# A change to a kernel

A Trainium2 kernel in raw Bass. Each change is traced through the code before it is run; then its result is given, and at the end why.

## The inputs

From the reference program:

~~~python
kernel_name = 'mk_flamingo_gated_d2_seqx_r4_99f862'
~~~

The reference program's inputs, by name, type and shape:

~~~text
x: float32 [4, 512, 512]
ctx_2048: float32 [4, 512, 512]
g_xattn: float32 [2]
g_ffn: float32 [2]
L0_ffn_w_gate: float32 [512, 8]
L0_ffn_wi_0: float32 [8, 512, 256]
L0_ffn_wi_1: float32 [8, 512, 256]
L0_ffn_wo: float32 [8, 256, 512]
L1_xattn_decay: float32 []
L1_xattn_W_in: float32 [512, 512]
L1_xattn_b_in: float32 [512]
L1_xattn_W_out: float32 [512, 512]
L1_xattn_b_out: float32 [512]
L1_xattn_gamma: float32 [512]
L1_xattn_beta: float32 [512]
L1_ffn_Wr: float32 [512, 64]
L1_ffn_router_bias: float32 [64]
L1_ffn_Wg: float32 [64, 512, 128]
L1_ffn_Wu: float32 [64, 512, 128]
L1_ffn_Wd: float32 [64, 128, 512]
L1_ffn_Sg: float32 [2, 512, 512]
L1_ffn_Su: float32 [2, 512, 512]
L1_ffn_Sd: float32 [2, 512, 512]
~~~

## The kernel

This version passes the check below. Parts that the changes do not touch are left out, as marked.

~~~python
from contextlib import ExitStack
import concourse.bass as bass
from concourse import mybir
F32 = mybir.dt.float32
F32R = mybir.dt.float32r
BF16 = mybir.dt.bfloat16
I32 = mybir.dt.int32
U32 = mybir.dt.uint32
ALU = mybir.AluOpType
ACT = mybir.ActivationFunctionType
AX = mybir.AxisListType
P = 128
B, SEQ, D = 4, 512, 512
TILES = B * SEQ // P
TPB = SEQ // P
DB = D // P
HEAD = 64
E0, M0 = 8, 256
E1, H1, TOP1, CAP1 = 64, 128, 4, 128
NSH, HSH = 2, 512
LN_EPS = 1e-5
E0_STRIDE = B * SEQ + P
L0_TILES = (B * SEQ * 2 + E0 * (P - 1)) // P
DUMMY_ROW = E0 * E0_STRIDE
TAB0_ROWS = DUMMY_ROW + E0 * P
ZERO_CHUNKS = 2 * E0
W_RING = 12
W_EARLY = 9
X_RING = 8
X_EARLY = 4
# ... lines 31 to 36 stand in the diff
        if alone:
            eng.wait_ge(sem, alone)
        eng.wait_ge(sem, value)
    elif value > 0:
        eng.wait_ge(sem, value)
# ... lines 42 to 45 left out
def valid(*tiles, n=TILES):
    return all(not isinstance(k, int) or 0 <= k < n for k in tiles)
def steps(eng, step, n, ring, lead, tail):
    first, last = max(-(-lead // ring), -(-4 // ring)), (n - lead) // ring
# ... lines 50 to 56 left out
def build(nc, A, out):
    ctx = ExitStack()
    with ctx:
        def sb(name, shape, dt=F32, c=ctx, side=None):
            return c.enter_context(nc.sbuf_tensor(name, shape, dt, side=side))
        bank = [ctx.enter_context(nc.psum_tensor(f"bank{n}", [P, 512], F32)) for n in range(8)]
        x_sb = sb("x_sb", [P, TILES, D])
        ident = sb("ident", [P, P])
        identb = sb("identb", [P, P], BF16)
        onesb = sb("onesb", [P, P], BF16)
        before = sb("before", [P, P], BF16)
        iota_e = sb("iota_e", [P, E1])
        base0 = sb("base0", [P, E0])
# ... lines 70 to 73 left out
        slot0 = sb("slot0", [P, TILES, 2], I32)
        take0 = sb("take0", [P, TILES, 2], I32)
        shared_space = ExitStack()
        summary = sb("summary", [P, B, D], F32, shared_space)
        shared_space.close()
        split_space = sb("split_space", [P, B * D], F32R)
        mstate = sb("mstate", [P, DB, B])
        tinfo = sb("tinfo", [1, L0_TILES, 2], I32)
        bin_col = sb("bin_col", [P, DB])
# ... lines 83 to 88 stand in the diff
        sums1 = nc.dram_tensor("sums1", (B * SEQ, D), F32, kind="Internal").ap()
        out_rows = out.rearrange("b t d -> (b t) d")
        out_begun = ctx.enter_context(nc.semaphore("out_begun"))
        arena0 = ExitStack()
        later = ExitStack()
        with arena0:
            w01 = sb("w01", [P, E0 * DB, 2 * M0], F32, arena0, "right")
# ... lines 96 to 101 stand in the diff
            scattered0 = [ctx.enter_context(nc.semaphore(f"scattered_{n}")) for n in ("even", "odd")]
# ... lines 103 to 105 left out
                T["zeros"] = sb("zeros", [P, XW], F32, held)
                T["chosen"] = sb("chosen", [P, 2, E0], BF16, held)
                T["ccol"] = sb("ccol", [P, 2, TPB], F32, held)
                T["ucol"] = sb("ucol", [P, DB, B], F32, held)
                T["ones"] = sb("ones", [P, E0], F32, held)
                T["win"], T["wout"] = (sb(n, [P, DB, D], F32, held) for n in ("win", "wout"))
# ... lines 112 to 135 left out
def attention(nc, A, T):
    c = ExitStack()
    with c:
        def sb(name, shape, dt=F32):
            return c.enter_context(nc.sbuf_tensor(name, shape, dt))
        def sem(name):
            return c.enter_context(nc.semaphore(name))
        x_sb, bank = T["x_sb"], T["bank"]
        ident, identb, onesb, before = T["ident"], T["identb"], T["onesb"], T["before"]
        gates, iota_e, base0, rowid = T["gates"], T["iota_e"], T["base0"], T["rowid"]
        w01, wo0, s_w0, s_zero1 = T["w01"], T["wo0"], T["s_w0"], T["s_zero1"]
        zeros, chosen = T["zeros"], T["chosen"]
# ... lines 148 to 153 left out
        attn = sb("attn", [P, D])
        numer = sb("numer", [P, D])
        xnT = sb("xnT", [P, DB, P])
# ... lines 157 to 167 left out
        mask = sb("mask", [P, 2, E0], BF16)
        rows = sb("rows", [P, E0])
        junk = sb("junk", [P, 2, E0])
        slotf = sb("slotf", [P, 2])
# ... lines 172 to 193 stand in the diff
        k_hi, k_lo, q_parts = (parts.enter_context(nc.sbuf_tensor(n, [P, 2, 2, D], F32R)) for n in ("k_hi", "k_lo", "q_parts"))
# ... lines 195 to 200 left out
        pm_full, pm_read = sem("pm_full"), sem("pm_read")
# ... lines 202 to 208 stand in the diff
        s_full, p_ready, p_used, qk_done = sem("s_full"), sem("p_ready"), sem("p_used"), sem("qk_done")
        sums_ready, po_read, x1_ready = sem("sums_ready"), sem("po_read"), sem("x1_ready")
        xnT_full, xnT_ready = sem("xnT_full"), sem("xnT_ready")
        lg_full, mask_ready, pos_full, pos_read = sem("lg_full"), sem("mask_ready"), sem("pos_full"), sem("pos_read")
        slot_ready = sem("slot_ready")
        scattered = T["scattered0"]
        pS, pO, pM, pT = bank[0:2], bank[2:6], bank[6], bank[7]
        x_v = A["x"].rearrange("b (t p) d -> p (b t) d", p=P)
        ctx_at = [T["wout"][:, n, :] for n in range(4)] + [ctx_late[:, n, :] for n in range(TILES - 4)]
        c_v = A["ctx_2048"].rearrange("b (t p) d -> p (b t) d", p=P)
        first_rough = (pM, pO[2], pO[3], pT)
        NA = 3
        SMALL = 16 * 4
# ... lines 222 to 228 stand in the diff
            at = A["ctx_2048"].rearrange("b (g h c) d -> (b g) h c d", h=2, c=HEAD)
            src = at[t] if isinstance(t, int) else at[bass.ds(t, 1)].rearrange("o h c d -> h (o c) d")
# ... lines 231 to 238 left out
        def pad(eng, experts_):
            eng.wait_ge(pad_ready, 1)
            for e in experts_:
                first = eng.value_load(padrow[0:1, e:e + 1], min_val=0, max_val=TAB0_ROWS - P)
                eng.dma_start(T["tab0"][bass.ds(first, P), :], zeros[:, 0:D]).then_inc(T["s_padded"], 16)
        @block.sync
        def _(sp):
            sp.dma_start(x_sb[:, 0:NA, :], x_v[:, 0:NA, :]).then_inc(s_xA, 16)
# ... lines 247 to 252 left out
            sp.dma_start(x_sb[:, NA:, :], x_v[:, NA:, :]).then_inc(s_xB, 16)
# ... lines 254 to 261 stand in the diff
            wo0_v = wo0[:].rearrange("p (e b) d -> p e b d", e=E0)
            def pick(t, u):
                return t[u] if isinstance(u, int) else t[bass.ds(u, 1)].rearrange("o r d -> (o r) d")
            def behind(u):
                at = [w01_v[:, u, :, 0:M0], w01_v[:, u, :, M0:2 * M0], wo0_v[:, u]] if isinstance(u, int) else [
                    x.rearrange("p o b m -> p (o b) m") for x in (
                        w01_v[:, bass.ds(u, 1), :, 0:M0], w01_v[:, bass.ds(u, 1), :, M0:2 * M0], wo0_v[:, bass.ds(u, 1)])]
                for x, name in zip(at, ("L0_ffn_wi_0", "L0_ffn_wi_1", "L0_ffn_wo")):
                    sp.dma_start(x, pick(A[name], u).rearrange("(b p) m -> p b m", p=P)).then_inc(s_w0, 16)
                for n in range(2):
                    chunk = t1[u * 2 + n] if isinstance(u, int) else \
                        t1[bass.ds(u * 2 + n, 1)].rearrange("o p r d -> p (o r) d")
                    sp.dma_start(chunk, zeros[:].unsqueeze(1).broadcast_to(
                        [P, E1 * CAP1 // (ZERO_CHUNKS * P), XW])).then_inc(s_zero1, 16)
# ... lines 276 to 282 stand in the diff
                    sp.wait_ge(k_lo_ready, t - 1)
                    load_k(sp, t, n)
                    if n == 0:
# ... lines 286 to 294 stand in the diff
            sp.wait_ge(k_lo_ready, TILES)
            load_context(0)
            sp.wait_ge(qk_done, TILES)
            for n in range(1, 4):
# ... lines 299 to 305 stand in the diff
            nc.gpsimd.memset(onesb[:], 1.0)
            nc.gpsimd.memset(zeros[:], 0.0)
            pool.drain()
# ... lines 309 to 315 stand in the diff
            nc.gpsimd.memset(power[:], -0.5)
            nc.gpsimd.iota(iota_e[:], [[1, E1]], base=0, channel_multiplier=0, allow_small_or_imprecise_dtypes=True)
            nc.gpsimd.iota(base0[:], [[E0_STRIDE, E0]], base=0, channel_multiplier=0,
                           allow_small_or_imprecise_dtypes=True)
            nc.gpsimd.iota(T["base1"][:], [[CAP1, E1]], base=0, channel_multiplier=0,
                           allow_small_or_imprecise_dtypes=True)
# ... lines 322 to 328 stand in the diff
            pool.drain()
# ... lines 330 to 344 left out
            for i in range(-3, TILES + 3):
# ... lines 346 to 351 left out
                if i == TILES + 2:
                    pool.wait_ge(pad_ready, 1)
                    for e in range(6, E0):
                        nc.gpsimd.indirect_dma_start(T["tab0"], bass.IndirectOffsetOnAxis(padrow[:, e:e + 1], 0),
                                                     zeros[:, 0:D], None).then_inc(T["s_padded_too"], 16)
                if valid(i + 2):
                    s = i % 2
                    need(pool, q_split, i + 2)
                    nc.gpsimd.tensor_scalar(q[:], x_sb[:, i + 2, :], ln1[:, s, 0:1], ln1[:, s, 1:2],
                                            ALU.mult, ALU.add).then_inc(q_ready, 1)
                if valid(i + 1):
                    low_half(i + 1, 0)
                if valid(i - 1):
                    pool.wait_ge(po_read, i)
# ... lines 366 to 375 stand in the diff
                    pool.drain()
# ... lines 377 to 396 left out
        @block.tensor
# ... lines 398 to 414 stand in the diff
                    last.then_inc(ctx_summed, 1)
            def counts():
                nc.tensor.matmul(pS[0][:, 0:E0], onesb[:], mask[:, (TILES - 1) % 2, :], start=True, stop=False)
# ... lines 418 to 423 stand in the diff
                last.then_inc(sum_full, 1)
            def context_columns():
                pe.wait_ge(urow_ready, 1)
# ... lines 427 to 432 stand in the diff
                    for part in (k_hi, k_lo):
                        last = nc.tensor.matmul(pS[h][:], part[:, s, h, sb_ * P:sb_ * P + P], q_parts[:, s, h, :],
# ... lines 435 to 455 left out
            def step(i, u, odd):
                s, o = odd, 1 - odd
# ... lines 458 to 466 stand in the diff
                        need(pe, po_read, i - 1)
                        pe.wait_ge(v_loaded[s], u * 32 + 32)
                    for h in range(2):
# ... lines 470 to 473 left out
# ... lines 474 to 486 stand in the diff
                        if b == 0:
                            need(pe, q_split, i + 2)
# ... lines 489 to 501 stand in the diff
# ... lines 502 to 504 left out
                    if b == 2 and valid(i - 2):
                        need(pe, xnT_ready, i - 1)
                        for d in range(DB):
                            last = nc.tensor.matmul(pT[:, 0:E0], xnT[:, d, :], wg[:, d, :],
# ... lines 509 to 516 stand in the diff
            nc.scalar.activation(decay[0:1, 1:2], decay[0:1, 0:1], ACT.Exp, scale=-1.0)
            nc.scalar.activation(gates[:], graw[:], ACT.Tanh).then_inc(gates_ready, 1)
            def step(i, u, odd):
                s, o = odd, 1 - odd
                for b in range(4):
# ... lines 522 to 552 left out
                    if b == 3 and valid(i - 1):
# ... lines 554 to 556 left out
# ... lines 557 to 567 stand in the diff
            def state_weights():
                dve.wait_ge(gates_ready, 1)
                nc.vector.tensor_scalar(decay[0:1, 2:3], decay[0:1, 1:2], 1.0, None, ALU.add)
# ... lines 571 to 578 stand in the diff
# ... lines 579 to 583 left out
                last.then_inc(wsel_ready, 1)
# ... lines 585 to 595 left out
            def choose(k, s):
                dve.drain()
                nc.vector.max_index(i8[:], m8[:], logits[:])
                nc.vector.tensor_copy(row(T["top0"], k), m8[:, 0:2])
                dve.drain()
                nc.vector.tensor_copy(idxf[:], i8[:, 0:2])
                dve.drain()
                for c_ in range(2):
                    nc.vector.tensor_scalar(onehot[:, c_, :], iota_e[:, 0:E0], idxf[:, c_:c_ + 1], None, ALU.is_equal)
                dve.drain()
                nc.vector.tensor_tensor(mask[:, s, :], onehot[:, 0, :], onehot[:, 1, :],
                                        ALU.add).then_inc(mask_ready, 1)
            def place(k, s):
# ... lines 609 to 617 left out
                nc.vector.tensor_copy(row(T["slot0"], k), slotf[:]).then_inc(slot_ready, 1)
            def step(i, u, odd):
                s, o = odd, 1 - odd
                if isinstance(i, int) and i == NA - 3:
# ... lines 622 to 627 stand in the diff
                        rough_max(i + 1, o, m)
                    if m < 3 and valid(i - 1):
                        dve.drain()
                        need(dve, sums_ready, i)
                        cols_ = (slice(0, D // 2), slice(D // 2, 3 * D // 4), slice(3 * D // 4, D))[m]
                        last = nc.vector.reciprocal(attn[:, cols_], attn[:, cols_])
                        if m != 1:
# ... lines 635 to 641 stand in the diff
                        nc.vector.bn_stats(bn[:, 1, :], row(x_sb, i + 3))
                    if m == 4 and cols:
                        a, z = cols[0], cols[-1] + 1
# ... lines 645 to 650 stand in the diff
                            nc.vector.bn_aggr(mv[:, n, :], bn[:, n, :])
                        dve.drain()
# ... lines 653 to 662 stand in the diff
# ... lines 663 to 666 left out
                nc.vector.tensor_copy(padrow[:], padf[:]).then_inc(pad_ready, 1)
                nc.vector.tensor_scalar(nti[:], nti[:], 7, None, ALU.logical_shift_right)
                dve.drain()
                nc.vector.tensor_copy(ntf[:], nti[:])
# ... lines 671 to 684 stand in the diff
                dve.drain()
                nc.vector.scalar_tensor_tensor(trow[:], tskip[:], float(P), trow[:], ALU.mult, ALU.add)
# ... lines 687 to 706 stand in the diff
                dve.drain()
                dve.wait_ge(s_bias, 32)
# ... lines 709 to 716 stand in the diff
        def sb(name, shape, dt=F32):
            return c.enter_context(nc.sbuf_tensor(name, shape, dt))
        def sem(name):
            return c.enter_context(nc.semaphore(name))
        bank, ident, tinfo, w01, wo0 = T["bank"], T["ident"], T["tinfo"], T["w01"], T["wo0"]
# ... lines 722 to 730 left out
# ... lines 731 to 736 stand in the diff
# ... lines 737 to 741 left out
        pX, pH, pI, pY = bank[0:2], bank[2:4], bank[4:6], bank[6:8]
        winT, ucol, mstate, bin_col = T["win"], T["ucol"], T["mstate"], T["bin_col"]
        mrow = T["wout"][0:B, 0, :]
        mrow_full, mrow_ready = sem("m_row_full"), sem("m_row_ready")
        block = c.enter_context(nc.Block(no_gpsimd_drain=True))
# ... lines 747 to 791 left out
        def _(pe):
            def step(i, u, q):
                s, o = q % 2, 1 - q % 2
                if valid(i + 1, n=N):
# ... lines 796 to 798 left out
# ... lines 799 to 804 stand in the diff
                        for part, (x, w) in enumerate(((x_hi, up_hi), (x_lo, up_hi), (x_hi, up_lo))):
# ... lines 806 to 820 left out
                if valid(i - 1, n=N):
                    need(pe, inT_ready, i)
                    need(pe, y_ready, i - 2)
                    for m in range(MB):
                        need(pe, dn_lo_ready, (i - 1) * MB + (m + 1))
                        for part, (h, w) in enumerate(((in_hi, dn_hi), (in_lo, dn_hi), (in_hi, dn_lo))):
# ... lines 827 to 841 stand in the diff
            act.wait_ge(T["s_w0"], 16 * 3 * E0)
            def first_half(i):
                need(act, half_used, i)
                e = expert(act, tinfo, i)
                nc.scalar.copy(up_hi[:, 0:HALF, :], blocks(w01, e * DB, HALF)).then_inc(up_hi_ready, 1)
                return e
            def second_half(e):
                nc.scalar.copy(up_hi[:, HALF:DB, :], blocks(w01, e * DB + HALF, HALF)).then_inc(up_hi_ready, 1)
# ... lines 850 to 875 left out
        def _(dve):
# ... lines 877 to 881 left out
            def step(i, u, q):
# ... lines 883 to 891 left out
                if valid(i + 1, n=N):
                    need(dve, x_hi_ready, i + 2)
# ... lines 894 to 902 stand in the diff
                if valid(i, n=N):
                    need(dve, g_ready, i + 1)
                    need(dve, inT_full, i - 1)
                    nc.vector.tensor_tensor(inter[:, s, :], act_g[:], pH[s][:, M0:2 * M0],
# ... lines 907 to 918 stand in the diff
def middle(nc, A, T):
    c = ExitStack()
    with c:
        def sb(name, shape, dt=F32):
            return c.enter_context(nc.sbuf_tensor(name, shape, dt))
        def sem(name):
            return c.enter_context(nc.semaphore(name))
        x_sb, bank, ident, onesb, before = T["x_sb"], T["bank"], T["ident"], T["onesb"], T["before"]
        gates, iota_e, summary = T["gates"], T["iota_e"], T["summary"]
        flat_hi, flat_lo, w_hi, w_lo = T["flat_hi"], T["flat_lo"], T["w_hi"], T["w_lo"]
        stage = T["stage_gate"][:], T["stage_up"]
        top0, take0 = T["top0"], T["take0"]
        pX, pL, pC, pG, pU = bank[0:2], bank[2], bank[3], bank[4:6], bank[6:8]
        pY = pG + pU
# ... lines 933 to 954 left out
        mask = sb("mask1", [P, TPB, E1], BF16)
        chosen = T["chosen1"]
        junk = sb("junk1", [P, TPB * TOP1, E1])
        posf = sb("posf", [P, TPB * TOP1])
        woutT, mstate = summary, T["mstate"]
# ... lines 960 to 982 left out
        lg_full, mask_ready, pos_full, pos_read = (sem(n) for n in (
            "lg1_full", "mask1_ready", "pos1_full", "pos1_read"))
# ... lines 985 to 992 left out
        block = c.enter_context(nc.Block(no_gpsimd_drain=True))
# ... lines 994 to 1134 left out
            def positions(g):
                need(pe, mask_ready, g + 1)
                need(pe, pos_read, g)
                for j in range(TPB):
                    nc.tensor.matmul(places_of(j), before[:], mask[:, j, :], start=True, stop=False)
                    for i in range(j):
                        nc.tensor.matmul(places_of(j), onesb[:], mask[:, i, :], start=False, stop=False)
                    last = nc.tensor.matmul(places_of(j), onesb[:], chosen[:], start=False, stop=True)
                last.then_inc(pos_full, 1)
# ... lines 1144 to 1293 left out
            def choose(g):
                need(dve, lg_full, g * TPB + TPB)
                nc.vector.tensor_tensor(logits[:], pL[:, 0:TPB * E1].rearrange("p (j e) -> p j e", j=TPB),
                                        bias_r[:].unsqueeze(1).broadcast_to([P, TPB, E1]), ALU.add)
                dve.drain()
                for j in range(TPB):
                    nc.vector.max(m8[:, j, :], logits[:, j, :])
                dve.drain()
                for j in range(TPB):
                    nc.vector.max_index(i8[:, j, :], m8[:, j, :], logits[:, j, :])
                nc.vector.tensor_tensor(wt1[:], m8[:, :, 0:TOP1], m8[:, :, 0:1].broadcast_to([P, TPB, TOP1]),
                                        ALU.subtract).then_inc(less_max, 1)
                dve.drain()
# ... lines 1307 to 1610 left out
def experts(nc, A, T):
    c = ExitStack()
    with c:
        def sb(name, shape, dt=F32):
            return c.enter_context(nc.sbuf_tensor(name, shape, dt))
        def sem(name):
            return c.enter_context(nc.semaphore(name))
        bank, ident = T["bank"], T["ident"]
        x_sb, hidden, w_sd = T["x_sb"], T["hidden"], T["w_sd"]
        RING = 8
        loaded = T["s_w1"]
        slots = [expert_slot(T, n) for n in range(W_RING)]
# ... lines 1623 to 1638 left out
        added = [sem(f"m1_added_{n}") for n in range(SUMS)]
        xT_full, xT_ready, h_full, g_ready, h_ready = (sem(n) for n in (
            "m1_xT_full", "m1_xT_ready", "m1_h_full", "m1_g_ready", "m1_h_ready"))
        y_full, y_ready = sem("m1_y_full"), sem("m1_y_ready")
        down_hi_ready, down_lo_ready = sem("m1_down_hi_ready"), sem("m1_down_lo_ready")
        back_full, back_read = sem("shared_back_full"), sem("shared_back_read")
        pX, pH, pY, pB = bank[0:2], bank[2:4], bank[4:6], bank[6:8]
        CHUNKS = SharedExperts.CHUNKS
        BACK = 4
        LATE = TPB - AT_ONCE
        late_hidden, FIRST_LATE = T["late_hidden"], (B - 2) * TPB + AT_ONCE
        JOIN = BACK + LATE * CHUNKS + 5
# ... lines 1651 to 1657 stand in the diff
# ... lines 1658 to 1680 left out
        def _(pool):
            pool.wait_ge(T["out_begun"], 16 * B)
            for e in range(E1):
                if e == JOIN:
                    pool.wait_ge(back_read, LATE)
                    pool.wait_ge(added[e % SUMS], entries(e) - 16)
                    nc.gpsimd.dma_start(T["out_rows"].rearrange("(t p) d -> p t d", p=P)[:, FIRST_LATE:FIRST_LATE + LATE, :],
                                        x_sb[:, FIRST_LATE:FIRST_LATE + LATE, :],
                                        accum_op=ALU.add).then_inc(added[e % SUMS], 16)
                if e >= SUMS:
                    pool.wait_ge(added[e % SUMS], entries(e))
                pool.wait_ge(y_ready, e + 1)
                nc.gpsimd.indirect_dma_start(
                    tables[e % SUMS], bass.IndirectOffsetOnAxis(token[:, e % META:e % META + 1], 0), y[:, e % RING, :], None,
                    bounds_check=B * SEQ - 1, oob_is_err=False, compute_op=ALU.add).then_inc(added[e % SUMS], 16)
            for s in range(SUMS):
# ... lines 1697 to 1707 stand in the diff
                s, o = i % 2, 1 - i % 2
# ... lines 1709 to 1757 left out
        def _(dve):
            for i in range(E1 + 1):
# ... lines 1760 to 1778 left out
                if i >= 1:
                    dve.wait_ge(y_full, i)
                    if i > RING:
                        dve.wait_ge(added[(i - 1 - RING) % SUMS], entries(i - 1 - RING + SUMS))
                    m = (i - 1) % META
                    nc.vector.tensor_scalar(y[:, (i - 1) % RING, :], pY[o][:], weight[:, m:m + 1], None,
                                            ALU.mult).then_inc(y_ready, 1)
                if back_at(i - 1) and back_at(i - 1)[1] == CHUNKS - 1:
# ... lines 1787 to 1790 left out
# ... lines 1791 to 1797 stand in the diff
        self.nc, self.T = nc, T
        n = self.CHUNKS
        self.g = c.enter_context(nc.sbuf_tensor(f"sh_gate_{tag}", [P, 2, SEQ], F32))
        self.up_full, self.g_ready, self.h_ready, self.y_full, self.y_read = (
            c.enter_context(nc.semaphore(f"sh_{s}_{tag}")) for s in ("up_full", "g_ready", "h_ready", "y_full", "y_read"))
    def up(self, pe, c, n, gate, up, cols, fresh, split=None):
        nc, T = self.nc, self.T
# ... lines 1805 to 1845 left out
def kernel(**inputs):
# ... lines 1847 to 1852 left out
    for name in INPUTS:
# ... lines 1854 to 1857 left out
        A[name] = nc.dram_tensor(f"in_{name}", a.shape, mybir.dt.from_np(a.dtype), kind="ExternalInput").ap()
    for name in ("W_in", "W_out"):
        a = np.ascontiguousarray(arrays[f"in_L1_xattn_{name}"].T)
        arrays[f"in_{name}_turned"] = a
        A[f"{name}_turned"] = nc.dram_tensor(f"in_{name}_turned", a.shape, F32, kind="ExternalInput").ap()
    turned = arrays["in_ctx_2048"].reshape(TILES, 2, HEAD, TPB, P).transpose(0, 4, 1, 3, 2)
    arrays["in_ctx_by_column"] = np.ascontiguousarray(turned)
    A["ctx_by_column"] = nc.dram_tensor("in_ctx_by_column", turned.shape, F32, kind="ExternalInput").ap()
# ... lines 1866 to 1869 left out
~~~

## The check

Each version is built for the chip and then run in the instruction-level simulator with its race detector on. The run must end, and the outputs must be finite and agree with the reference within bounds. A version can fail by a data race, a semaphore race, a deadlock, NaN or inf, wrong values, a read of memory that it has not written, or a refusal by the build. The simulator fills memory that was never written with NaN and refuses most reads of bytes that still belong to an earlier tile.

## Change 1, to the kernel above

~~~diff
--- before.py
+++ after.py
@@ -31,6 +31,7 @@
 XW = D + 16
 NO_TOKEN = 1 << 20
 SUMS = 2
+EARLY_ROWS = 1
 AT_ONCE = 1
 def need(eng, sem, value, alone=0):
     if not isinstance(value, int):
@@ -83,6 +84,8 @@
         power1 = sb("power", [P, TPB])
         tokens1 = sb("tokens", [P, TILES], I32)
         chosen1 = sb("chosen1", [P, E1], BF16)
+        ntf0 = sb("ntf", [P, E0])
+        padrow0 = sb("padrow", [P, E0], I32)
         tab0 = nc.dram_tensor("tab0", (TAB0_ROWS, D), F32, kind="Internal").ap()
         ytab0 = nc.dram_tensor("ytab0", (L0_TILES * P, D), F32, kind="Internal").ap()
         tab1 = nc.dram_tensor("tab1", (E1 * CAP1, XW), F32, kind="Internal").ap()
@@ -96,6 +99,7 @@
             wo0 = sb("wo0", [P, E0 * (M0 // P), D], F32, arena0, "right")
             s_w0 = arena0.enter_context(nc.semaphore("weights0_loaded"))
             s_padded = ctx.enter_context(nc.semaphore("table0_padded"))
+            ucol_ready = ctx.enter_context(nc.semaphore("ucol_ready"))
             s_padded_too = ctx.enter_context(nc.semaphore("table0_padded_too"))
             s_zero1 = ctx.enter_context(nc.semaphore("table1_zeroed"))
             s_win = ctx.enter_context(nc.semaphore("w_in_loaded"))
@@ -172,22 +176,19 @@
         wg = sb("wg", [P, DB, E0])
         graw = sb("graw", [P, 4])
         ccol, ucol, ones = T["ccol"], T["ucol"], T["ones"]
-        flip = xnT[:, 0, :]
+        flip = sb("flip", [P, P])
         decay = sb("decay", [1, 4])
         kdec = sb("kdec", [1, 1])
         invt = sb("invt", [1, 1])
-        crow = attn[0:1, :]
+        crow = sb("crow", [1, SEQ])
         wsel = sb("wsel", [P, B, TPB, B])
         urow = sb("urow", [B, D])
-        padf, padrow = sb("padf", [P, E0]), sb("padrow", [P, E0], I32)
-        cnt, ntf, nti = sb("cnt", [P, E0]), sb("ntf", [P, E0]), sb("nti", [P, E0], I32)
+        padf, padrow = sb("padf", [P, E0]), T["padrow0"]
+        cnt, ntf, nti = sb("cnt", [P, E0]), T["ntf0"], sb("nti", [P, E0], I32)
         cum = sb("cum", [1, E0])
         texp, tskip, trow = (sb(n, [1, L0_TILES]) for n in ("texp", "tskip", "trow"))
         csum = sb("csum", [P, 1])
-        usum = sb("usum", [P, 4 * TILES])
-        big = sb("big", [P, L0_TILES * E0])
-        past = big[0:1, 0:L0_TILES * E0].rearrange("p (t e) -> p t e", e=E0)
-        slots = usum[:, 2 * TILES:4 * TILES]
+        past = sb("past", [1, L0_TILES, E0])
         iota_i = iota_e[0:1, 0:L0_TILES]
         bin_col, woutT = T["bin_col"], T["summary"]
         parts = ExitStack()
@@ -202,7 +203,7 @@
         k_hi_ready, k_lo_ready, q_ready = sem("k_hi_ready"), sem("k_lo_ready"), sem("q_ready")
         q_hi_ready, q_split, recip_ready = sem("q_hi_ready"), sem("q_split"), sem("recip_ready")
         var_ready, ln2_ready, xn_ready = sem("var_ready"), sem("ln2_ready"), sem("xn_ready")
-        ctx_loaded = [sem(f"ctx_loaded_{n}") for n in range(2)]
+        ctx_loaded = [sem(f"ctx_loaded_{n}") for n in range(TILES // 4)]
         ctx_summed, ln_done = sem("ctx_summed"), sem("ln_done")
         cnt_full, pad_ready, sum_full = sem("cnt_full"), sem("pad_ready"), sem("weights_sum_full")
         s_bias = sem("summary_bias_loaded")
@@ -222,7 +223,7 @@
         crow_ready, col_full, col_ready = sem("crow_ready"), sem("col_full"), sem("col_ready")
         wsel_ready = sem("wsel_ready")
         urow_ready, uT_full = sem("urow_ready"), sem("uT_full")
-        block = c.enter_context(nc.Block())
+        block = c.enter_context(nc.Block(no_gpsimd_drain=True))
         def rough_bank(k, m):
             return first_rough[m % len(first_rough)] if isinstance(k, int) and k == 0 else pM
         def load_k(eng, t, slot):
@@ -254,8 +255,6 @@
             for t in range(2):
                 load_v(sp, t, t)
             sp.wait_ge(consts_ready, 1)
-            sp.dma_start(T["tab0"][DUMMY_ROW:, :].rearrange("(r p) d -> p r d", p=P),
-                         zeros[:, 0:D].unsqueeze(1).broadcast_to([P, E0, D])).then_inc(s_zero1, 16)
             t1 = T["tab1"].rearrange("(n r p) d -> n p r d", p=P, n=ZERO_CHUNKS)
             sums = T["sums1"].rearrange("(n r p) d -> n p r d", p=P, n=E0)
             w01_v = w01[:].rearrange("p (e b) m -> p e b m", e=E0)
@@ -276,7 +275,6 @@
                 chunk = sums[u] if isinstance(u, int) else sums[bass.ds(u, 1)].rearrange("o p r d -> p (o r) d")
                 sp.dma_start(chunk, zeros[:, 0:D].unsqueeze(1).broadcast_to(
                     [P, B * SEQ // (E0 * P), D])).then_inc(s_zero1, 16)
-            behind(0)
             with sp.Fori(1, TILES // 2) as u:
                 for n in range(2):
                     t = u * 2 + n
@@ -286,9 +284,12 @@
                         behind(u)
                     sp.wait_ge(p_used, u * 16 + (n * 8 - 8))
                     load_v(sp, t, n)
+            behind(0)
+            sp.dma_start(T["tab0"][DUMMY_ROW:, :].rearrange("(r p) d -> p r d", p=P),
+                         zeros[:, 0:D].unsqueeze(1).broadcast_to([P, E0, D])).then_inc(s_zero1, 16)
             def load_context(n):
                 for t in range(4 * n, 4 * n + 4):
-                    sp.dma_start(ctx_at[t], c_v[:, t, :]).then_inc(ctx_loaded[min(n, 1)], 16)
+                    sp.dma_start(ctx_at[t], c_v[:, t, :]).then_inc(ctx_loaded[n], 16)
             sp.dma_start(woutT[:], A["W_out_turned"].rearrange("(b p) d -> p b d", p=P)).then_inc(s_bias, 16)
             sp.dma_start(bin_col[:], A["L1_xattn_b_in"].rearrange("(b p) -> p b", p=P),
                          allow_slow_non_contiguous=True).then_inc(s_bias, 16)
@@ -299,7 +300,7 @@
                 load_context(n)
             sp.wait_ge(p_used, 8 * TILES)
             sp.dma_start(T["win"][:], A["W_in_turned"].rearrange("(b p) d -> p b d", p=P)).then_inc(T["s_win"], 16)
-            pad(sp, range(0, 4))
+            pad(sp, range(0, 3))
         @block.gpsimd
         def _(pool):
             nc.gpsimd.memset(ident[:], 0.0)
@@ -309,7 +310,7 @@
             nc.gpsimd.iota(zeros[:, D:D + 1].bitcast(I32), [[0, 1]], base=NO_TOKEN, channel_multiplier=1)
             nc.gpsimd.memset(vT[:, :, :, 1, :], 1.0)
             nc.gpsimd.memset(chosen[:], 0.0)
-            nc.gpsimd.memset(flip, 0.0)
+            nc.gpsimd.memset(flip[:], 0.0)
             nc.gpsimd.memset(ones[:], 1.0)
             nc.gpsimd.memset(invt[:], 1.0 / SEQ)
             nc.gpsimd.memset(wsel[:], 0.0)
@@ -322,7 +323,7 @@
             nc.gpsimd.iota(rowid[:], [[0, 1]], base=0, channel_multiplier=1, allow_small_or_imprecise_dtypes=True)
             pool.drain()
             nc.gpsimd.affine_select(ident[:], ident[:], [[-1, P]], ALU.not_equal, 1.0, base=0, channel_multiplier=1)
-            nc.gpsimd.affine_select(flip, flip, [[1, P]], ALU.not_equal, 1.0, base=1 - P, channel_multiplier=1)
+            nc.gpsimd.affine_select(flip[:], flip[:], [[1, P]], ALU.not_equal, 1.0, base=1 - P, channel_multiplier=1)
             nc.gpsimd.affine_select(before[:], onesb[:], [[1, P]], ALU.is_ge, 0.0, base=-1, channel_multiplier=-1)
             pool.drain()
             nc.gpsimd.tensor_copy(identb[:], ident[:])
@@ -366,10 +367,13 @@
                     for n in range(2):
                         cols_ = slice(n * D // 2, (n + 1) * D // 2)
                         pool.wait_ge(recip_ready, 2 * i + n - 1)
-                        nc.gpsimd.tensor_tensor(attn[:, cols_], attn[:, cols_], numer[:, cols_], ALU.mult)
-                    pool.drain()
-                    nc.gpsimd.tensor_tensor(x_sb[:, i - 1, :], x_sb[:, i - 1, :], attn[:],
-                                            ALU.add).then_inc(x1_ready, 1)
+                        last = nc.gpsimd.tensor_tensor(attn[:, cols_], attn[:, cols_], numer[:, cols_], ALU.mult)
+                    if i == TILES:
+                        last.then_inc(x1_ready, 1)
+                    else:
+                        pool.drain()
+                        nc.gpsimd.tensor_tensor(x_sb[:, i - 1, :], x_sb[:, i - 1, :], attn[:],
+                                                ALU.add).then_inc(x1_ready, 1)
                 if valid(i + 1):
                     low_half(i + 1, 1)
                 if valid(i + 2) and i < 0:
@@ -398,17 +402,18 @@
         def _(pe):
             pe.wait_ge(consts_ready, 1)
             pe.wait_ge(s_small, SMALL)
-            pe.wait_ge(crow_ready, 1)
-            for j in range(TPB):
-                last = nc.tensor.matmul(pM[:, j:j + 1], crow[0:1, j * P:j * P + P], ones[0:1, 0:1], start=True, stop=True)
-            last.then_inc(col_full, 1)
-            pe.wait_ge(col_ready, 1)
-            nc.tensor.matmul(pM[:, 0:TPB], flip, ccol[:, 0, :], start=True, stop=True).then_inc(col_full, 1)
-            pe.wait_ge(wsel_ready, 1)
+            def decay_column():
+                pe.wait_ge(crow_ready, 1)
+                for j in range(TPB):
+                    last = nc.tensor.matmul(pM[:, j:j + 1], crow[0:1, j * P:j * P + P], ones[0:1, 0:1], start=True, stop=True)
+                last.then_inc(col_full, 1)
+            def turned_column():
+                pe.wait_ge(col_ready, 1)
+                nc.tensor.matmul(pM[:, 0:TPB], flip[:], ccol[:, 0, :], start=True, stop=True).then_inc(col_full, 1)
             def weighted_context(tiles):
                 for t in tiles:
-                    if t in (0, 4):
-                        pe.wait_ge(ctx_loaded[t // 4], 16 * (TILES - 4) if t else 64)
+                    if t % 4 == 0:
+                        pe.wait_ge(ctx_loaded[t // 4], 64)
                     last = nc.tensor.matmul(pM[0:B, :], wsel[:, t // TPB, t % TPB, :], ctx_at[t],
                                             start=(t == 0), stop=(t == TILES - 1))
                 if t == TILES - 1:
@@ -418,6 +423,7 @@
                 nc.tensor.matmul(pS[0][:, 0:E0], onesb[:], chosen[:, (TILES - 1) % 2, :], start=False,
                                  stop=True).then_inc(cnt_full, 1)
             def weights_sum():
+                pe.wait_ge(wsel_ready, 1)
                 for j in range(TPB):
                     last = nc.tensor.matmul(pS[1][:, 0:1], ccol[:, 1, j:j + 1].broadcast_to([P, P]), ones[:, 0:1],
                                             start=(j == 0), stop=(j == TPB - 1))
@@ -427,6 +433,16 @@
                 for n in range(DB):
                     last = nc.tensor.transpose(pM[:, n * B:n * B + B], urow[:, n * P:n * P + P], ident[0:B, 0:B])
                 last.then_inc(uT_full, 1)
+            def first_projections():
+                pe.wait_ge(T["s_win"], 16)
+                pe.wait_ge(T["ucol_ready"], 1)
+                for n in range(EARLY_ROWS):
+                    nc.tensor.matmul(T["bank"][6][0:B, :], ucol[:, n, :], T["win"][:, n, :], start=(n == 0), stop=False)
+            def positions(i, o):
+                need(pe, mask_ready, i - 2)
+                nc.tensor.matmul(pT[:, 0:E0], before[:], mask[:, o, :], start=True, stop=False)
+                nc.tensor.matmul(pT[:, 0:E0], onesb[:], chosen[:, o, :], start=False,
+                                 stop=True).then_inc(pos_full, 1)
             def scores(i, s, sb_):
                 for h in range(2):
                     need(pe, p_ready, i * 8 + (sb_ * 2 + h - 1))
@@ -458,9 +474,16 @@
                 if valid(i):
                     need(pe, q_split, i + 1)
                     need(pe, k_lo_ready, i + 1)
+                late = isinstance(i, int) and i >= TILES
                 for b in range(4):
                     if valid(i):
                         scores(i, s, b)
+                    if late and b == 0 and valid(i - 3):
+                        positions(i, o)
+                    if isinstance(i, int) and (i, b) == (TILES - 1, 1):
+                        decay_column()
+                    if isinstance(i, int) and (i, b) == (TILES - 1, 3):
+                        turned_column()
                     if b > 0 and valid(i + 1):
                         rough(i + 1, o, (None, 1, 3, 5)[b])
                     if b == 1 and valid(i):
@@ -474,13 +497,8 @@
                         if b == 3 and h == 0 and valid(i + 1):
                             rough(i + 1, o, 6)
                     if b == 0 and valid(i - 3):
-                        need(pe, mask_ready, i - 2)
-                        nc.tensor.matmul(pT[:, 0:E0], before[:], mask[:, o, :], start=True, stop=False)
-                        nc.tensor.matmul(pT[:, 0:E0], onesb[:], chosen[:, o, :], start=False,
-                                         stop=True).then_inc(pos_full, 1)
-                        if isinstance(i, int) and i == TILES + 1:
-                            weights_sum()
-                            weighted_context(range(6, 9))
+                        if not late:
+                            positions(i, o)
                         if isinstance(i, int) and i == TILES + 2:
                             counts()
                     if valid(i + 1):
@@ -489,13 +507,14 @@
                             need(pe, k_hi_ready, i + 2)
                         rough(i + 1, o, (0, 2, 4, 7)[b])
                     if isinstance(i, int) and (i, b) == (TILES, 1):
+                        weights_sum()
                         weighted_context(range(0, 2))
                     if isinstance(i, int) and (i, b) == (TILES, 3):
-                        weighted_context(range(2, 6))
+                        weighted_context(range(2, 9))
                     if isinstance(i, int) and (i, b) == (TILES + 1, 1):
                         weighted_context(range(9, 10))
                     if isinstance(i, int) and (i, b) == (TILES + 1, 3):
-                        weighted_context(range(10, 13))
+                        weighted_context(range(10, 12))
                     if b == 0 and valid(i - 2):
                         need(pe, pos_read, i - 2)
                         need(pe, xn_ready, i - 1)
@@ -509,8 +528,9 @@
                                                     start=(d == 0), stop=(d == DB - 1))
                         last.then_inc(lg_full, 1)
             steps(pe, step, TILES, 2, 2, 3)
-            weighted_context(range(13, TILES))
+            weighted_context(range(12, TILES))
             context_columns()
+            first_projections()
         @block.scalar
         def _(act):
             act.wait_ge(s_small, SMALL)
@@ -557,11 +577,13 @@
                         nc.scalar.activation(xn[:, o, :], row(x_sb, i - 1), ACT.Identity,
                                              scale=ln2[:, o, 0:1], bias=ln2[:, o, 1:2]).then_inc(xn_ready, 1)
             steps(act, step, TILES, 2, 2, 2)
-            pad(act, range(4, 6))
+            pad(act, range(3, 4))
             act.wait_ge(ctx_summed, 1)
             nc.scalar.copy(urow[:], pM[0:B, :]).then_inc(urow_ready, 1)
+            pad(act, range(4, 5))
             act.wait_ge(uT_full, 1)
-            nc.scalar.copy(ucol[:].rearrange("p n b -> p (n b)"), pM[:, 0:DB * B])
+            nc.scalar.copy(ucol[:].rearrange("p n b -> p (n b)"), pM[:, 0:DB * B]).then_inc(T["ucol_ready"], 1)
+            pad(act, range(5, 6))
         @block.vector
         def _(dve):
             dve.wait_ge(consts_ready, 1)
@@ -571,8 +593,9 @@
                 dve.drain()
                 nc.vector.reciprocal(kdec[:], decay[0:1, 2:3])
                 dve.drain()
-                nc.vector.tensor_tensor_scan(crow, kdec[:].broadcast_to([1, SEQ]), invt[:].broadcast_to([1, SEQ]),
+                nc.vector.tensor_tensor_scan(crow[:], kdec[:].broadcast_to([1, SEQ]), invt[:].broadcast_to([1, SEQ]),
                                              0.0, ALU.mult, ALU.add).then_inc(crow_ready, 1)
+            def decay_columns():
                 dve.wait_ge(col_full, 1)
                 nc.vector.tensor_copy(ccol[:, 0, :], pM[:, 0:TPB]).then_inc(col_ready, 1)
                 dve.wait_ge(col_full, 2)
@@ -622,6 +645,8 @@
                     dve.wait_ge(s_xB, 16)
                 cols = [n for n, k in enumerate((i - 1, i + 3)) if valid(k)]
                 for m in range(8):
+                    if m == 0 and isinstance(i, int) and i == TILES + 2:
+                        summed_bias()
                     if m == 0 and valid(i - 3):
                         place(i - 3, o)
                     if valid(i + 1):
@@ -635,7 +660,6 @@
                             last.then_inc(recip_ready, 1)
                     if m == 2 and isinstance(i, int) and i == TILES:
                         largest(i - 2)
-                        choose(i - 2, s)
                     if m == 3 and valid(i + 3):
                         if isinstance(i, int):
                             dve.wait_ge(s_xA, 16)
@@ -645,6 +669,9 @@
                         need(dve, ln_done, i + 3)
                         if valid(i - 1):
                             need(dve, x1_ready, i, alone=1)
+                            if isinstance(i, int) and i == TILES:
+                                nc.vector.tensor_tensor(x_sb[:, i - 1, :], x_sb[:, i - 1, :], attn[:], ALU.add)
+                                dve.drain()
                             nc.vector.bn_stats(bn[:, 0, :], row(x_sb, i - 1))
                         dve.drain()
                         for n in cols:
@@ -653,10 +680,12 @@
                         nc.vector.tensor_scalar(ve[:, a:z], mv[:, a:z, 1], LN_EPS, None, ALU.add).then_inc(var_ready, 1)
                     if m == 5 and valid(i - 2) and not (isinstance(i, int) and i == TILES):
                         largest(i - 2)
-                    if m == 7 and valid(i - 2) and not (isinstance(i, int) and i == TILES):
+                    if m == 7 and valid(i - 2):
                         choose(i - 2, s)
-                if isinstance(i, int) and i == -3:
+                if isinstance(i, int) and i == TILES - 2:
                     state_weights()
+                if isinstance(i, int) and i == TILES - 1:
+                    decay_columns()
             def tiles_of_experts():
                 dve.wait_ge(cnt_full, 1)
                 nc.vector.tensor_copy(cnt[:], pS[0][:, 0:E0])
@@ -671,14 +700,14 @@
                 dve.drain()
                 nc.vector.tensor_tensor_scan(cum[:], ones[0:1, 0:E0], ntf[0:1, :], 0.0, ALU.mult, ALU.add)
                 dve.drain()
-                nc.vector.tensor_tensor(past, iota_i.unsqueeze(2).broadcast_to([1, L0_TILES, E0]),
+                nc.vector.tensor_tensor(past[:], iota_i.unsqueeze(2).broadcast_to([1, L0_TILES, E0]),
                                         cum[:].unsqueeze(1).broadcast_to([1, L0_TILES, E0]), ALU.is_ge)
                 dve.drain()
-                nc.vector.tensor_reduce(texp[:], past, AX.X, ALU.add)
-                dve.drain()
-                nc.vector.tensor_tensor(past, past, ntf[0:1, :].unsqueeze(1).broadcast_to([1, L0_TILES, E0]), ALU.mult)
-                dve.drain()
-                nc.vector.tensor_reduce(tskip[:], past, AX.X, ALU.add)
+                nc.vector.tensor_reduce(texp[:], past[:], AX.X, ALU.add)
+                dve.drain()
+                nc.vector.tensor_tensor(past[:], past[:], ntf[0:1, :].unsqueeze(1).broadcast_to([1, L0_TILES, E0]), ALU.mult)
+                dve.drain()
+                nc.vector.tensor_reduce(tskip[:], past[:], AX.X, ALU.add)
                 nc.vector.tensor_scalar(trow[:], texp[:], float(E0_STRIDE), None, ALU.mult)
                 dve.drain()
                 nc.vector.tensor_tensor(tskip[:], iota_i, tskip[:], ALU.subtract)
@@ -687,20 +716,6 @@
                 dve.drain()
                 nc.vector.tensor_copy(T["tinfo"][0:1, :, 0], trow[:])
                 nc.vector.tensor_scalar(T["tinfo"][0:1, :, 1], texp[:], float(E0 - 1), None, ALU.min)
-            def rows_of_results():
-                ge = big[:, 0:2 * TILES * (E0 - 1)].rearrange("p (t e) -> p t e", e=E0 - 1)
-                shape = [P, 2 * TILES, E0 - 1]
-                nc.vector.tensor_copy(slots, T["slot0"][:].rearrange("p t k -> p (t k)"))
-                nc.vector.tensor_scalar(ntf[:], ntf[:], float(P), float(-E0_STRIDE), ALU.mult, ALU.add)
-                dve.drain()
-                nc.vector.tensor_tensor(ge, slots.unsqueeze(2).broadcast_to(shape),
-                                        base0[:, 1:E0].unsqueeze(1).broadcast_to(shape), ALU.is_ge)
-                dve.drain()
-                nc.vector.tensor_tensor(ge, ge, ntf[:, 0:E0 - 1].unsqueeze(1).broadcast_to(shape), ALU.mult)
-                dve.drain()
-                nc.vector.tensor_reduce(usum[:, 0:2 * TILES], ge, AX.X, ALU.add)
-                dve.drain()
-                nc.vector.tensor_tensor(T["take0"][:].rearrange("p t k -> p (t k)"), slots, usum[:, 0:2 * TILES], ALU.add)
             def summed_bias():
                 dve.wait_ge(sum_full, 1)
                 nc.vector.tensor_copy(csum[:], pS[1][:, 0:1])
@@ -709,8 +724,6 @@
                 nc.vector.tensor_scalar(bin_col[:], bin_col[:], csum[:, 0:1], None, ALU.mult)
             steps(dve, step, TILES, 2, 3, 3)
             tiles_of_experts()
-            rows_of_results()
-            summed_bias()
 def mixture0(nc, A, T):
     c = ExitStack()
     with c:
@@ -731,6 +744,9 @@
         inter = sb("m0_inter", [P, 2, M0])
         in_hi, in_lo = (sb(f"m0_interT_{n}", [P, 2, MB, P], F32R) for n in ("hi", "lo"))
         y = sb("m0_y", [P, 2, D])
+        ge, slots, usum = (sb(f"m0_{n}", [P] + s) for n, s in (
+            ("past", [2 * TILES, E0 - 1]), ("slots", [2 * TILES]), ("passed", [2 * TILES])))
+        ntf, base0 = T["ntf0"], T["base0"]
         x_loaded = [sem(f"m0_x_loaded_{n}") for n in range(RING)]
         stored = [sem("m0_stored_even"), sem("m0_stored_odd")]
         xT_full, x_hi_ready, x_lo_ready = sem("xT_full"), sem("x_hi_ready"), sem("x_lo_ready")
@@ -799,6 +815,9 @@
                     for d in range(DB):
                         last = nc.tensor.transpose(pX[o][:, d * P:d * P + P], xb[:, n, d * P:d * P + P], ident[:])
                     last.then_inc(xT_full, 1)
+                if isinstance(i, int) and i == -1:
+                    nc.tensor.matmul(pY[0][0:B, :], ucol[:, DB - 1, :], winT[:, DB - 1, :], start=False,
+                                     stop=True).then_inc(mrow_full, 1)
                 def up(half):
                     need(pe, up_lo_ready, 2 * i + (half + 1))
                     for d in range(half * HALF, half * HALF + HALF):
@@ -827,15 +846,13 @@
                             last = nc.tensor.matmul(pY[o][:], h[:, o, m, :], w[:, m, :], start=(m == 0 and part == 0),
                                                     stop=(m == MB - 1 and part == 2))
                         last.then_inc(y_full if m == MB - 1 else dn_used, 1)
-                if isinstance(i, int) and i == -1:
+                if isinstance(i, int) and i == 0:
                     pe.wait_ge(mrow_ready, 1)
                     for n in range(DB):
                         last = nc.tensor.transpose(pY[1][:, n * B:n * B + B], mrow[:, n * P:n * P + P], ident[0:B, 0:B])
                     last.then_inc(mrow_full, 1)
-            pe.wait_ge(T["s_win"], 16)
-            for n in range(DB):
-                last = nc.tensor.matmul(pY[0][0:B, :], ucol[:, n, :], winT[:, n, :], start=(n == 0), stop=(n == DB - 1))
-            last.then_inc(mrow_full, 1)
+            for n in range(EARLY_ROWS, DB - 1):
+                nc.tensor.matmul(pY[0][0:B, :], ucol[:, n, :], winT[:, n, :], start=False, stop=False)
             steps(pe, step, N, RING, 1, 1)
         @block.scalar
         def _(act):
@@ -894,9 +911,8 @@
                     nc.vector.tensor_tensor(x_lo[:, o].rearrange("p d t -> p (d t)"), pX[o][:],
                                             x_hi[:, o].rearrange("p d t -> p (d t)"), ALU.subtract).then_inc(x_lo_ready, 1)
                 if isinstance(i, int) and i == -1:
-                    dve.wait_ge(mrow_full, 2)
-                    nc.vector.tensor_tensor(mstate[:], pY[1][:, 0:DB * B].rearrange("p (n b) -> p n b", b=B),
-                                            bin_col[:].unsqueeze(2).broadcast_to([P, DB, B]), ALU.add)
+                    dve.wait_ge(mrow_full, 1)
+                    nc.vector.tensor_copy(mrow, pY[0][0:B, :]).then_inc(mrow_ready, 1)
                 if valid(i + 1, n=N) and valid(i, n=N):
                     e = expert(dve, tinfo, i + 1)
                     split_up(i + 1, e, 0)
@@ -907,12 +923,28 @@
                                             ALU.mult).then_inc(in_ready, 1)
                 if valid(i + 1, n=N) and valid(i, n=N):
                     split_up(i + 1, e, 1)
+                if isinstance(i, int) and i == 0:
+                    dve.wait_ge(mrow_full, 2)
+                    nc.vector.tensor_tensor(mstate[:], pY[1][:, 0:DB * B].rearrange("p (n b) -> p n b", b=B),
+                                            bin_col[:].unsqueeze(2).broadcast_to([P, DB, B]), ALU.add)
+            def rows_of_results():
+                shape = [P, 2 * TILES, E0 - 1]
+                nc.vector.tensor_copy(slots[:], T["slot0"][:].rearrange("p t k -> p (t k)"))
+                nc.vector.tensor_scalar(ntf[:], ntf[:], float(P), float(-E0_STRIDE), ALU.mult, ALU.add)
+                dve.drain()
+                nc.vector.tensor_tensor(ge[:], slots[:].unsqueeze(2).broadcast_to(shape),
+                                        base0[:, 1:E0].unsqueeze(1).broadcast_to(shape), ALU.is_ge)
+                dve.drain()
+                nc.vector.tensor_tensor(ge[:], ge[:], ntf[:, 0:E0 - 1].unsqueeze(1).broadcast_to(shape), ALU.mult)
+                dve.drain()
+                nc.vector.tensor_reduce(usum[:], ge[:], AX.X, ALU.add)
+                dve.drain()
+                nc.vector.tensor_tensor(T["take0"][:].rearrange("p t k -> p (t k)"), slots[:], usum[:], ALU.add)
             e0 = expert(dve, tinfo, 0)
             for half in range(2):
                 split_up(0, e0, half)
-            dve.wait_ge(mrow_full, 1)
-            nc.vector.tensor_copy(mrow, pY[0][0:B, :]).then_inc(mrow_ready, 1)
             steps(dve, step, N, RING, 1, 1)
+            rows_of_results()
 def expert(eng, tinfo, i):
     at = tinfo[0:1, i, 1:2] if isinstance(i, int) else tinfo[0:1, bass.ds(i, 1), 1:2].rearrange("p o d -> p (o d)")
     return eng.value_load(at, min_val=0, max_val=E0 - 1)
@@ -1651,7 +1683,7 @@
         PARTS = 4
         tables = T["sums1"], T["out_rows"]
         rest = T["summary"]
-        rest_loaded, rest_ready, stored = sem("rest_loaded"), sem("rest_ready"), sem("out_stored")
+        rest_loaded, joined = sem("rest_loaded"), added[0]
         block = c.enter_context(nc.Block(no_gpsimd_drain=True))
         def back_at(i):
             return divmod(i - BACK, CHUNKS) if 0 <= i - BACK < (LATE + TPB) * CHUNKS else None
@@ -1697,11 +1729,11 @@
                 pool.wait_ge(added[s], entries(E1 + s))
             whole, part = (t.rearrange("(n p r) d -> n p (r d)", n=PARTS, p=P) for t in (T["out_rows"], T["sums1"]))
             for n in range(PARTS - 1):
-                nc.gpsimd.dma_start(whole[n], part[n], max_dma_last_dim=2 * 4 * D, accum_op=ALU.add).then_inc(stored, 16)
-            pool.wait_ge(rest_ready, 1)
+                nc.gpsimd.dma_start(whole[n], part[n], max_dma_last_dim=2 * 4 * D, accum_op=ALU.add).then_inc(joined, 16)
+            pool.wait_ge(back_read, TPB + 1)
             nc.gpsimd.dma_start(T["out_rows"].rearrange("(t p) d -> p t d", p=P)[:, TILES - TPB:, :], rest[:],
-                                accum_op=ALU.add).then_inc(stored, 16)
-            pool.wait_ge(stored, 16 * PARTS)
+                                accum_op=ALU.add).then_inc(joined, 16)
+            pool.wait_ge(joined, 16 * E1 // SUMS + 16 * PARTS)
         @block.tensor
         def _(pe):
             for i in range(-1, E1 + 1):
@@ -1791,7 +1823,7 @@
                     nc.vector.tensor_scalar(x_sb[:, FIRST_LATE + j, :], pB[j % 2][:], T["gates"][:, 3:4], None,
                                             ALU.mult).then_inc(back_read, 1)
             dve.wait_ge(rest_loaded, 16)
-            nc.vector.tensor_tensor(rest[:], rest[:], x_sb[:, TILES - TPB:, :], ALU.add).then_inc(rest_ready, 1)
+            nc.vector.tensor_tensor(rest[:], rest[:], x_sb[:, TILES - TPB:, :], ALU.add).then_inc(back_read, 1)
 class SharedExperts:
     CHUNKS = NSH * HSH // P
     def __init__(self, nc, T, c, tag):
~~~

### Trace

1. The diff, hunk by hunk.
- `EARLY_ROWS = 1`; `ntf0` and `padrow0` become outer tiles; new semaphore `ucol_ready`.
- `flip` and `crow` get their own SBUF; `big` and `usum` go; `past` is `[1, L0_TILES, E0]`.
- `ctx_loaded` becomes four semaphores; the attention block gets `no_gpsimd_drain`.
- The SP queue: dummy-row zeroing and `behind(0)` move after the loop; pads are redistributed.
- Pool: on `i == TILES` the residual add moves to DVE.
- PE: the decay columns move to step `TILES - 1`; `weights_sum`, `weighted_context`, `positions` move; `first_projections` writes bank 6.
- ACT: pads 3, 4, 5 interleave with the `urow` and `ucol` copies.
- DVE: `state_weights`, `decay_columns`, `summed_bias`, `choose` move; `rows_of_results` goes to `mixture0`.
- `mixture0`: the projection chain on bank 6 is finished at PE step -1, `mrow` transposed at step 0.
- `experts`: `rest_ready` and `stored` become `back_read` and `added[0]`.

2. Decay columns: can PE and DVE lock? DVE ends step 14 with `state_weights()`, raising `crow_ready`. PE at (15, 1) raises `col_full` to 1. DVE ends step 15, copies, raises `col_ready`; PE at (15, 3) waits on it. DVE step 15 needs `positions` of tile 12 (PE 15, b 0) and logits of tile 13 (PE 15, b 2), both before (15, 3). No cycle. Bank pM: the last rough tile is 15, reduced in DVE step 14 before `crow_ready`, so pM is free.

3. `weights_sum` waits `wsel_ready`, whose increment closes the column work. It writes pS[1] at (16, 1), after the scores of tile 15. `summed_bias` in DVE step 18 waits `sum_full` 1, and `s_bias` 32 is two loads of 16. These agree.

4. Context tiles: `load_context(n)` gives 4·16 = 64 on `ctx_loaded[n]`, and PE waits 64 at t = 0, 4, 8, 12. The ranges 0–1, 2–8, 9, 10–11, 12–15 cover 16 tiles. One semaphore per group removes any mixed-increment wait.

5. Last residual add: Pool at i = 16 raises `x1_ready` on the second multiply. DVE waits 16, adds into `x_sb[:, 15, :]`, drains, then runs `bn_stats`; ACT's read of the row comes after `var_ready`. The first half's multiply is earlier in Pool's FIFO, on the same partitions per core. Ordered.

6. `choose(14)` moves to m = 7 of DVE step 16. PE's `positions(17, o)` needs `mask_ready` 15, which that supplies; PE's logits at (16, 2) come first. The pT handover goes through DVE's `largest` and `choose`. No cycle.

7. Pads: SP 0–2, ACT 3, 4, 5, Pool 6–7: six on `s_padded`, as before (four plus two). ACT raises `ucol_ready` on the copy itself; PE's first projection writes bank 6 only after it, so the pM read is over. `s_win` is also awaited. Zeroing keeps the same increment counts on `s_zero1`.

8. Bank 6 in `mixture0`: row 0 has `start=True` in attention, rows 1–2 follow, and row 3 at step -1 closes with `mrow_full`. DVE copies `mrow`, and PE at step 0 transposes into `pY[1]`. Does step 1 or 2 overwrite too soon? At step 1 PE starts `pY[0]`, after `mrow_ready` was awaited at step 0. At step 2 `pY[1]` restarts with `need(pe, inT_ready, 2)`; interT of tile 1 comes from DVE's step 1 `inter`, issued after the `mstate` read of step 0. Closed by that data chain.

9. `rows_of_results` after the steps reads `slot0`, `ntf0` and `base0`, all outer tiles written in attention. `take0` is used later, in the middle stage. How `T` collects the new names stands in left-out lines; nothing is rested on it.

10. `joined = added[0]`: even experts give 32·16 = 512. CHUNKS = 1024/128 = 8, LATE = 3, so JOIN = 4 + 24 + 5 = 33, odd, and its increment goes to `added[1]`. The end wait 16·64/2 + 16·4 = 576 matches 512 + 3·16 + 16. Correct.

11. `pool.wait_ge(back_read, TPB + 1)` = 5. Which increments make 5? `back_at(i)` is `divmod(i - 4, 8)` for `0 <= i - 4 < (3 + 4) * 8`, giving j = 0..6. In the DVE loop the body under `back_at(i - 1)[1] == CHUNKS - 1` writes `x_sb[:, FIRST_LATE + j, :]` with `.then_inc(back_read, 1)`, once per j. FIRST_LATE = 8 + 1 = 9, so j = 0..6 reaches tiles 9..15. `rest` adds tiles 12..15, which confirms that j = 3..6 run here. So there are seven increments before the final `nc.vector.tensor_tensor(rest[:], ...)`, whose increment is the eighth.

12. Is the threshold 5 harmless through some other order? j = 4 ends at i - 1 - 4 = 39, i = 44, so `back_read` is 5 there. Pool reaches the wait after `y_ready` 64, issued in DVE's iteration i = 64; all seven increments precede (j = 6 at i = 60), so the wait is always already met. The last `y_ready` itself comes before the post-loop `dve.wait_ge(rest_loaded, 16)` and the add. Pool's waits on `added[s]` concern scatter DMAs only. Nothing makes Pool wait for the add into `rest`, nor for the load of it by `rest_loaded`.

13. The following `dma_start(..., rest[:], accum_op=ALU.add)` therefore reads `rest` unordered with the DVE write of the same SBUF bytes. The removed `pool.wait_ge(rest_ready, 1)` was the only order. The counts of `back_read` are all DVE increments in one stream, so the semaphore itself has a single incrementing engine; the fault lies on the data.

14. Weighing: attention and `mixture0` close in the lines printed. The `back_read` threshold is short by three (5 against 8) on every schedule, so a race on `rest` between DVE's add and Pool's accumulating DMA should be reported; stale values would be the consequence, met after the race. The forecast is a data race.

Verdict before the run: it fails with a data race (chance of passing: 5 in 100).

### Result

The version failed with a data race.

~~~text
RaceCondition: Single-core race (core 0)
READ(summary) without proper synchronization with prior op WRITE(summary) that updates rest_loaded to 16, but this READ only waited on rest_loaded >= 0. Both are SDMA packets (numbered per (queue, engine) ring, over the whole run, in the order their producers registered them): prior is packets on HWDGE queue of SP (qSPDynamicHW) engines 0,1,2,3,4,5,6,7,8,9,10,11,12,13,14,15 (#522 on engine 0); current is packets on SWDGE queue 0 (qPoolDynamic) engines 0,1,2,3,4,5,6,7,8,9,10,11,12,13,14,15 (#198 on engine 0): different DMA queues, and nothing but a waited semaphore orders packets across queues. [cut]
Prior Instruction I-8599 :  SP DMACopy wait:S[m1_y_full]>=64 out=[dt.float32@summary_set:[[2048, 128], [512, 4], [1, 512]]] in=[dt.float32@sums1_set+786432:[[512, 128], [65536, 4], [1, 512]]] queue=qSPDynamicHW mode=Copy oob_is_err=True cce_op=AluOpType.bypass single_packet=False ant_dge_precooked=True  update:S[rest_loaded]+=16
Current Instruction I-8930 :  PL DMACopy wait:S[shared_back_read]>=5 out=[dt.float32@out_set+786432:[[512, 128], [65536, 4], [1, 512]]] in=[dt.float32@summary_set:[[2048, 128], [512, 4], [1, 512]]] queue=qPoolDynamic mode=Copy oob_is_err=True cce_op=AluOpType.add single_packet=False ant_dge_precooked=False  update:S[m1_added_0]+=16
~~~

## Trying a fix

Steps 11 to 13 found it: `shared_back_read` >= 5 admits I-8930's read of `summary` (`rest`) without the final DVE add, which alone carries I-8599's `rest_loaded` 16 onward. The wait must count eight: `LATE + TPB` copies plus that add. The message is cut.

~~~diff
--- before.py
+++ after.py
@@ -1731,5 +1731,5 @@
             for n in range(PARTS - 1):
                 nc.gpsimd.dma_start(whole[n], part[n], max_dma_last_dim=2 * 4 * D, accum_op=ALU.add).then_inc(joined, 16)
-            pool.wait_ge(back_read, TPB + 1)
+            pool.wait_ge(back_read, LATE + TPB + 1)
             nc.gpsimd.dma_start(T["out_rows"].rearrange("(t p) d -> p t d", p=P)[:, TILES - TPB:, :], rest[:],
                                 accum_op=ALU.add).then_inc(joined, 16)
~~~

Seven copies raise `back_read` to 7, so 8 can only come from the add into `rest`, itself behind `rest_loaded` 16; load, add and accumulating DMA are then ordered. The add does not depend on this Pool wait, so no cycle forms. Remaining risks are a left-out condition that makes fewer copies, which would deadlock, and a second race hidden behind this one, likely on `added[0]`. The final count of 576 agrees, so a pass is expected. Chance of passing: 91 in 100.

The patched version passed the check.

The pass confirms that the wait for 8 is reached and orders the load, the add and the accumulating DMA; the patched version was not run on a chip. The patch cures the fault, keeps the merged semaphores and restores only the order that `rest_ready` gave. The fear of fewer copies was a guess at left-out lines, and the pass rules it out. The suspected second race on `added[0]` did not show.

## Why change 1 failed

The rule is in the message and in the Trainium skill's DMA page: packets on different queues are not ordered, and for these two DMAs, the earlier one on SP's queue, only a waited completion semaphore orders them. In the passing kernel `rest_ready`, raised by the add after `rest_loaded`, protected the read. A chip would be harmed too: the accumulate could read bytes not yet loaded or not yet added.

The trace in hindsight. The forecast was right, for the real cause. Steps 11 to 13 decided it, with 5 against 8 counted correctly; step 13 put DVE's add in the pair, while the message names SP's load, which step 12 mentioned.

Step 12 is false in "concern scatter DMAs only": `added[1]` also receives the 16 of the plain accumulating `dma_start` at JOIN = 33, as step 10 itself found. This does not touch the conclusion, since that DMA does not write `rest`.

Step 11 rested partly on left-out lines for the condition around the seven copies; the patched version's pass with a threshold of 8 shows that at least eight increments arrive. Step 14 says too much in "close in the lines printed": the bodies of `rough_max` and `largest`, on which steps 2 and 6 rest, stand in left-out lines. For steps 2 to 10 the pass of the patched version speaks for the simulator only.

To carry over. When a dedicated semaphore is folded into a shared counter, list every increment of that counter in order and check that the new threshold includes the very increment the old wait stood for.
